# A change to a kernel

A Trainium2 kernel in raw Bass. Each change is traced through the code before it is run; then its result is given, and at the end why.

## The inputs

The reference program's inputs, by name, type and shape:

~~~text
L0_attn_x: float32 [4, 512, 512]
L0_attn_wq: float32 [512, 4096]
L0_attn_wk: float32 [512, 1024]
L0_attn_wv: float32 [512, 1024]
L0_attn_wo: float32 [4096, 512]
L0_ffn_weight: float32 [512, 512]
L0_ffn_scale_param: float32 [512]
L0_c: float32 [4, 512]
L0_wmod: float32 [512, 3072]
L1_attn_Wq: float32 [512, 512]
L1_attn_bq: float32 [512]
L1_attn_Wk: float32 [512, 512]
L1_attn_bk: float32 [512]
L1_attn_Wv: float32 [512, 512]
L1_attn_bv: float32 [512]
L1_attn_Wo: float32 [512, 512]
L1_attn_bo: float32 [512]
L1_ffn_route_w: float32 [8, 512]
L1_ffn_A: float32 [8, 16, 512]
L1_ffn_Bw: float32 [8, 512, 16]
L1_c: float32 [4, 512]
L1_wmod: float32 [512, 3072]
~~~

## The kernel

This version passes the check below. Parts that the changes do not touch are left out, as marked.

~~~python
from contextlib import ExitStack
import numpy as np
import concourse.bass as bass
from concourse import mybir
F32 = mybir.dt.float32
F32R = mybir.dt.float32r
BF16 = mybir.dt.bfloat16
I32 = mybir.dt.int32
ALU = mybir.AluOpType
ACT = mybir.ActivationFunctionType
AX = mybir.AxisListType
P = 128
B, T, D = 4, 512, 512
KT = D // P
HB = 2
NT = HB * T // P
TT = T // P
G, R0, HD = 8, 4, 128
H1, D1 = 32, 16
THRESH = 0.001
# ... lines 21 to 29 left out
    low, high = 1024 / 1.0, 1024 / 4.0
# ... lines 31 to 40 left out
    parts = [cos, sin * sign, np.eye(P), mask, ranks]
# ... lines 42 to 47 left out
    def sb(self, name, shape, dt=F32):
        return self.ctx.enter_context(self.nc.sbuf_tensor(f"{self.name}_{name}", shape, dt))
    def ps(self, name, shape):
        return self.ctx.enter_context(self.nc.psum_tensor(f"{self.name}_{name}", shape, F32))
    def sem(self, name):
        s = self.ctx.enter_context(self.nc.semaphore(f"{self.name}_{name}", num=FIRST_SEM + len(self.sems)))
        self.sems.append(s.num)
        return s
# ... lines 56 to 72 left out
        sp = st.sb("sp", [P, KT])
# ... lines 74 to 79 left out
        w_in = st.sem("w_in")
# ... lines 81 to 93 left out
            def _(sp_):
                for l, c in enumerate((a["c0T"], a["c1T"])):
                    sp_.dma_start(cT[:, :, l * B:(l + 1) * B],
                                  c.rearrange("(k p) b -> p k b", p=P)).then_inc(c_in, 16)
                for l, m in enumerate((a["wmod0"], a["wmod1"])):
                    sp_.dma_start(wm[l][:], m.rearrange("(k p) n -> p k n", p=P)).then_inc(wm_in[l], 16)
                sp_.wait_ge(gate_step, 5)
                sp_.dma_start(a["gates"].rearrange("g b d -> b g d"), gate[:]).then_inc(rows_out, 16)
                sp_.wait_ge(rows_out, 32)
            @block.scalar
            def _(act):
                act.dma_start(held.consts[:], a["tables"]).then_inc(const_in, 16)
                act.dma_start(w[:], a["w_sign"].rearrange("(k p) n -> p k n", p=P)).then_inc(w_in, 16)
                act.dma_start(sp[:], a["scale_param"]).then_inc(w_in, 16)
                act.wait_ge(c_in, 32)
                nc.scalar.activation(ec[:], cT[:], ACT.Exp, scale=-1.0).then_inc(c_exp, 1)
                act.wait_ge(gate_step, 6)
                act.dma_start(a["row_scale"].rearrange("(k p) -> p k", p=P), rs[:], allow_slow_non_contiguous=True).then_inc(rows_out, 16)
                act.wait_ge(const_in, 16)
# ... lines 113 to 182 left out
        turned = st.sem("turned")
# ... lines 184 to 187 left out
        w_in = st.sem("w_in")
# ... lines 189 to 258 left out
            def _(pe):
                for b in range(HB):
                    for j in range(TT):
                        pe.wait_ge(xn_done, b * TT + j + 1)
                        for k in range(KT):
                            mm = pe.transpose(pT[b * KT + k][:, j * P:(j + 1) * P], xn[:, b * TT + j, k * P:(k + 1) * P],
                                              held.ident)
                    mm.then_inc(turned, 1)
            @block.scalar
            def _(act):
                if weights:
                    act.wait_ge(w_in, 48)
                    for what, i in FIRST_PARTS:
                        weights.split_hi(what, i).then_inc(split_hi, 1)
                for i in range(HB * KT):
                    b, k = i // KT, i % KT
                    act.wait_ge(turned, b + 1)
                    nc.scalar.activation(hf[:, i, :], pT[i][:], ACT.Identity,
                                         bias=held.modh[:, layer, ci, k, b:b + 1],
                                         scale=held.modh[:, layer, ci + 1, k, b:b + 1]).then_inc(scaled, 1)
# ... lines 279 to 283 left out
            def _(dve):
                nc.vector.tensor_copy(held.modh[:].rearrange("p l c k b -> p (l c k) b"),
                                      held.modT[:].rearrange("p l c k b -> p (l c k) b")[:, :, bass.ds(half * HB, HB)]
                                      ).then_inc(done, 1)
class GroupWeights:
    def __init__(self, ctx, nc, a):
        sb = lambda n, s, dt=F32: ctx.enter_context(nc.sbuf_tensor(n, s, dt))
# ... lines 291 to 293 left out
        self.qh, self.ql = sb("wqh", [P, KT, QW], F32R), sb("wql", [P, KT, QW], F32R)
# ... lines 295 to 303 left out
    def parts(self, what, i):
        if what == "q":
            s = slice(i * HD, (i + 1) * HD)
            return self.raw_q[:, :, s], self.qh[:, :, s], self.ql[:, :, s]
        if what == "kv":
            return self.raw_kv[:, i], self.kvh[:, i], self.kvl[:, i]
        return self.raw_o[:, i], self.oh[:, i], self.ol[:, i]
    def split_hi(self, what, i):
        raw, hi, lo = self.parts(what, i)
        return self.nc.scalar.copy(hi, raw)
    def split_lo(self, what, i):
        raw, hi, lo = self.parts(what, i)
# ... lines 316 to 331 left out
NARROW = 192
# ... lines 333 to 349 left out
def stage_groups(nc, held, a, wts, g):
    QS = HD ** -0.5
    with Stage(nc, "gqa") as st:
# ... lines 353 to 358 left out
        qh = [st.sb(f"qh{i}", [P, T], F32R) for i in range(2)]
        ql = [st.sb(f"ql{i}", [P, T], F32R) for i in range(2)]
        rot = [st.sb(f"rot{i}", [P, T]) for i in range(2)]
        full = [st.sb(f"full{i}", [P, T]) for i in range(2)]
        prob = [st.sb(f"prob{i}", [P, 10 * P]) for i in range(2)]
        pth, ptl = st.sb("pth", [P, 10 * P], F32R), st.sb("ptl", [P, 10 * P], F32R)
# ... lines 365 to 370 left out
        pS = [st.ps(f"pS{i}", [P, T]) for i in range(3)]
        pT = [st.ps(f"pT{i}", [P, T]) for i in range(2)]
        pO, pW = st.ps("pO", [P, T]), st.ps("pW", [P, D])
# ... lines 374 to 378 left out
        s_full, max_done, exp_done = st.sem("s_full"), st.sem("max_done"), st.sem("exp_done")
        recip, normed = st.sem("recip"), st.sem("normed")
# ... lines 381 to 383 left out
        w_hi, w_lo = st.sem("w_hi"), st.sem("w_lo")
# ... lines 385 to 395 left out
        with nc.Block() as block:
            @block.sync
            def _(sp):
                after = [g + 1, (g + 2) % G]
                for i in range(GB):
                    if i:
                        sp.wait_ge(w_lo, last_split(("q", "kv"), i))
                    wts.load_qkv(sp, qkv_in, after[i])
                    sp.wait_ge(w_lo, last_split(("o",), i))
                    wts.load_o(sp, wo_in, after[i])
                sp.wait_ge(wo_in, 16 * GB)
            @block.tensor
            def _(pe):
# ... lines 409 to 414 left out
                def project(e):
# ... lines 416 to 424 left out
                    for k in range(KT):
                        if kind == "Q":
                            c = slice((i % R0) * HD, (i % R0 + 1) * HD)
                            wh, wl = wts.qh[:, k, c], wts.ql[:, k, c]
                        else:
                            w = int(kind == "V")
                            wh, wl = wts.kvh[:, w, k, :], wts.kvl[:, w, k, :]
                        for wp, hp in ((wh, hh), (wh, hl), (wl, hh)):
                            mm = pe.matmul(bank[e][:], wp, hp[:, k, t], start=(n == 0), stop=(n == 3 * KT - 1))
                            n += 1
                    mm.then_inc(proj_full, 1)
                def turn_values(u):
# ... lines 437 to 439 left out
                    for j in range(TT):
                        mm = pe.transpose(pT[1][:, j * P:(j + 1) * P], vt[:, j * P:(j + 1) * P], held.ident)
                    mm.then_inc(v_turned, 1)
                def scores(n):
# ... lines 444 to 446 left out
                    for s, tiles in enumerate(S_OF):
                        if n:
                            pe.wait_ge(exp_done, 3 * (n - 1) + s + 1)
                        for i in tiles:
                            w, c = (i + 1) * P, S_AT[i][1]
                            t = slice(i * P, (i + 1) * P)
                            wide = max(w, NARROW)
# ... lines 454 to 457 left out
                            mm = pe.matmul(pS[s][:, c + w - P:c + w], held.identb[:], held.maskb[:], start=False, stop=True)
                        mm.then_inc(s_full, 1)
                def turn(n, jobs):
                    for k, js in jobs:
# ... lines 462 to 467 left out
                        for j in js:
                            for i in range(j, TT):
                                c = (PT_OFF[j] + (i - j) * P) % T
                                mm = pe.transpose(pT[k % 2][:, c:c + P],
                                                  prob[n % 2][:, P_OFF[i] + j * P:P_OFF[i] + (j + 1) * P], held.ident)
                        mm.then_inc(pt_full, 1)
                def weigh(n):
# ... lines 475 to 481 left out
                    for j, k in ((0, 0), (1, 1), (3, 1), (2, 2)):
# ... lines 483 to 486 left out
                        for vp, pp in ((vh, pth), (vh, ptl), (vl, pth)):
                            mm = pe.matmul(pO[:, T - w:], vp[u % 2][:, v], pp[:, pc], start=(m == 0), stop=(m == 11))
                            m += 1
                    mm.then_inc(o_full, 1)
                def out_proj(d):
                    pair, i = d // TT, d % TT
# ... lines 493 to 501 left out
                    for h in (2 * pair, 2 * pair + 1):
                        for op, wp in ((oh, wts.oh), (oh, wts.ol), (ol, wts.oh)):
                            mm = pe.matmul(wbank(d)[:], op[h % 4][:, t], wp[:, h % R0, :], start=(m == 0), stop=(m == 5))
# ... lines 505 to 533 left out
            def _(act):
                def leave(e):
# ... lines 536 to 545 left out
                    scale = QS if kind == "Q" else 1.0
# ... lines 547 to 553 left out
                def exps(n):
                    r = n % 2
                    for s, tiles in enumerate(S_OF):
# ... lines 557 to 560 left out
                        for i in tiles:
                            w, c = (i + 1) * P, S_AT[i][1]
                            ins = nc.scalar.activation(prob[r][:, P_OFF[i]:P_OFF[i] + w], pS[s][:, c:c + w], ACT.Exp,
                                                       bias=nmax[r][:, i:i + 1], accum_out=den[r][:, i:i + 1])
# ... lines 565 to 572 left out
                def weight_his(n):
                    for what, i, group, user in SPLITS[n]:
                        if what != "o":
                            act.wait_ge(qkv_in, 32 * group)
                            act.wait_ge(proj_full, user + 1)
                        elif user is not None:
                            act.wait_ge(wo_in, 16 * group)
                            act.wait_ge(w_full, user + 1)
                        wts.split_hi(what, i).then_inc(w_hi, 1)
# ... lines 582 to 605 left out
            def _(dve):
                def leave(e):
# ... lines 608 to 612 left out
                    scale = QS if kind == "Q" else 1.0
                    nc.vector.scalar_tensor_tensor(full[r % 2][:], bank[e][:], scale, held.cosT, ALU.mult,
                                                   ALU.mult).then_inc(cosed, 1)
                def value_los(u):
                    dve.wait_ge(v_hi, u + 1)
                    nc.vector.tensor_tensor(vl[u % 2][:], pT[1][:], vh[u % 2][:].bitcast(F32), ALU.subtract).then_inc(v_lo, 1)
                def rope_parts(e):
# ... lines 620 to 624 left out
                    if kind == "Q" and i >= 2:
                        dve.wait_ge(s_full, 3 * (i - 1))
                    if kind == "K" and i >= 2:
                        dve.wait_ge(s_full, 3 * R0 * (i - 1))
                    dst = kh[i % 2] if kind == "K" else qh[i % 2]
                    nc.vector.tensor_copy(dst[:], full[r % 2][:]).then_inc(rope_hi, 1)
                def maxes(n):
                    r = n % 2
                    if n >= 2:
                        dve.wait_ge(exp_done, 3 * (n - 1))
                    for s, tiles in enumerate(S_OF):
                        dve.wait_ge(s_full, 3 * n + s + 1)
                        for i in tiles:
                            w, c = (i + 1) * P, S_AT[i][1]
                            nc.vector.tensor_reduce(nmax[r][:, i:i + 1], pS[s][:, c:c + w], AX.X, ALU.max,
                                                    negate=True).then_inc(max_done, 1)
                def pt_los(n, ks):
                    for k in ks:
                        dve.wait_ge(pt_hi, 3 * n + k + 1)
                        c, w = PT_CHUNK[k]
                        nc.vector.tensor_tensor(ptl[:, c:c + w], pT[k % 2][:, 0:w], pth[:, c:c + w].bitcast(F32),
                                                ALU.subtract).then_inc(pt_lo, 1)
                def norms(n):
                    dve.wait_ge(exp_done, 3 * n + 3)
                    nc.vector.reciprocal(rden[n % 2][:], den[n % 2][:]).then_inc(recip, 1)
                    dve.wait_ge(recip, n + 1)
                    for i in range(TT):
                        p = prob[n % 2][:, P_OFF[i]:P_OFF[i] + (i + 1) * P]
                        ins = nc.vector.tensor_scalar(p, p, rden[n % 2][:, i:i + 1], None, ALU.mult)
                    ins.then_inc(normed, 1)
# ... lines 655 to 669 left out
                for n in range(NH):
# ... lines 671 to 694 left out
                    nc.vector.tensor_tensor(ol[n % 4][:], pO[:], oh[n % 4][:].bitcast(F32), ALU.subtract).then_inc(o_lo, 1)
# ... lines 696 to 698 left out
            def _(pool):
                def rope(e):
# ... lines 701 to 705 left out
                    nc.gpsimd.tensor_tensor(rot[r % 2][:], rot[r % 2][:], held.sinT, ALU.mult).then_inc(sined, 1)
                    pool.wait_ge(sined, r + 1)
                    pool.wait_ge(cosed, r + 1)
                    nc.gpsimd.tensor_tensor(full[r % 2][:], full[r % 2][:], rot[r % 2][:], ALU.add).then_inc(roped, 1)
                def rope_lo_part(e):
# ... lines 711 to 715 left out
                    hi, lo = (kh[i % 2], kl[i % 2]) if kind == "K" else (qh[i % 2], ql[i % 2])
                    nc.gpsimd.tensor_tensor(lo[:], full[r % 2][:], hi[:].bitcast(F32), ALU.subtract).then_inc(rope_lo, 1)
# ... lines 718 to 724 left out
                for n in range(NH):
# ... lines 726 to 728 left out
                    for what, i, group, user in SPLITS[n]:
                        done += 1
                        pool.wait_ge(w_hi, done)
                        wts.split_lo(what, i).then_inc(w_lo, 1)
def stage_sign_ffn(nc, held, a):
    with Stage(nc, "ffn0") as st:
# ... lines 735 to 742 left out
        ps = [st.ps(f"ps{i}", [P, D]) for i in range(NT)]
        w_in, rs_in = st.sem("w_in"), st.sem("rs_in")
        negs, signs = st.sem("negs"), st.sem("signs")
        full, scaled, clipped, equal, zeroed, marked, put = (st.sem(n) for n in
                                                             ("full", "scaled", "clipped", "equal", "zeroed", "marked", "put"))
        with nc.Block() as block:
            @block.sync
            def _(sp):
                sp.dma_start(wT[:], a["w_signT"].rearrange("(k p) n -> p k n", p=P)).then_inc(w_in, 16)
                sp.dma_start(rs[:], a["row_scale"].rearrange("(o d) -> o d", o=1).to_broadcast([P, D])).then_inc(rs_in, 16)
            @block.tensor
            def _(pe):
                for j in range(NT):
                    pe.wait_ge(signs, KT)
                    for k in range(KT):
                        for n, hp in enumerate((held.hh, held.hl)):
                            mm = pe.matmul(ps[j][:], hp[:, k, j * P:(j + 1) * P], sgn[:, k, :],
                                           start=(k == 0 and n == 0), stop=(k == KT - 1 and n == 1))
                    mm.then_inc(full, 1)
            @block.vector
            def _(dve):
                dve.wait_ge(w_in, 16)
                for k in range(KT):
                    nc.vector.tensor_scalar(neg[:, k], wT[:, k], 0.0, None, ALU.is_lt).then_inc(negs, 1)
                for k in range(KT):
                    dve.wait_ge(negs, k + 1)
                    nc.vector.scalar_tensor_tensor(sgn[:, k], wT[:, k], 0.0, neg[:, k], ALU.is_gt, ALU.subtract).then_inc(signs, 1)
                dve.wait_ge(rs_in, 16)
                for j in range(NT):
                    dve.wait_ge(full, j + 1)
                    nc.vector.tensor_tensor(z[:, j], ps[j][:], rs[:], ALU.mult).then_inc(scaled, 1)
                    dve.wait_ge(scaled, j + 1)
                    nc.vector.tensor_tensor(same[:, j], z[:, j], z[:, j], ALU.is_equal).then_inc(equal, 1)
                    nc.vector.tensor_scalar(wild[:, j], z[:, j], 0.0, 0.0, ALU.mult, ALU.not_equal).then_inc(marked, 1)
                for j in range(NT):
                    dve.wait_ge(marked, j + 1)
                    dve.wait_ge(zeroed, j + 1)
                    nc.vector.copy_predicated(z[:, j], wild[:, j], clip[:, j]).then_inc(put, 1)
            @block.gpsimd
            def _(pool):
                for j in range(NT):
                    pool.wait_ge(scaled, j + 1)
                    nc.gpsimd.tensor_scalar(clip[:, j], z[:, j], LIMIT, -LIMIT, ALU.min, ALU.max).then_inc(clipped, 1)
                    pool.wait_ge(clipped, j + 1)
                    pool.wait_ge(equal, j + 1)
                    nc.gpsimd.tensor_tensor(clip[:, j], clip[:, j], same[:, j], ALU.mult).then_inc(zeroed, 1)
def split_weight(nc, pool, raw, hi, lo, step, before):
# ... lines 790 to 795 stand in the diff
        raw = st.sb("raw", [P, 3, KT, D])
# ... lines 797 to 818 stand in the diff
                for i, n in enumerate(("w1q", "w1k", "w1v")):
# ... lines 820 to 872 stand in the diff
    with Stage(nc, "zero") as st:
        zeroed = st.sem("zeroed")
# ... lines 875 to 1004 stand in the diff
        raw = st.sb("raw", [P, KT, D])
        at = st.sb("at", [P, 2, KT, HB * T])
        wh, wl = st.sb("wh", [P, KT, D], F32R), st.sb("wl", [P, KT, D], F32R)
        bo = st.sb("bo", [P, D])
        ps = [st.ps(f"ps{i}", [P, D]) for i in range(8)]
        w_in, b_in, w_split, summed, hi, lo, full, biased = (st.sem(n) for n in (
            "w_in", "b_in", "w_split", "summed", "hi", "lo", "full", "biased"))
        a_in = [st.sem(f"a_in{b}") for b in range(HB)]
        with nc.Block() as block:
            @block.sync
            def _(sp):
                sp.dma_start(raw[:], a["w1o"].rearrange("(k p) n -> p k n", p=P)).then_inc(w_in, 16)
                for b in range(HB):
                    for k in range(KT):
                        for u in range(2):
                            sp.dma_start(at[:, u, k, b * T:(b + 1) * T].rearrange("p (q t) -> p q t", q=4),
                                         a["attn"][b, :, u, k * P:(k + 1) * P, :].rearrange("q p t -> p q t")).then_inc(a_in[b], 16)
                sp.dma_start(bo[:], a["b1o"].rearrange("(o d) -> o d", o=1).to_broadcast([P, D])).then_inc(b_in, 16)
            @block.gpsimd
            def _(pool):
                pool.wait_ge(w_in, 16)
                for k in range(KT):
                    split_weight(nc, pool, raw[:, k], wh[:, k], wl[:, k], w_split, 2 * k)
            @block.tensor
            def _(pe):
                pe.wait_ge(w_split, 2 * KT)
                for j in range(NT):
                    pe.wait_ge(lo, (j // TT + 1) * KT)
                    for k in range(KT):
                        for i, (hp, wp) in enumerate(((hh, wh), (hh, wl), (hl, wh))):
                            mm = pe.matmul(ps[j][:], hp[:, k, j * P:(j + 1) * P], wp[:, k, :],
                                           start=(k == 0 and i == 0), stop=(k == KT - 1 and i == 2))
                    mm.then_inc(full, 1)
            @block.scalar
            def _(act):
                for i in range(HB * KT):
                    b, k = i // KT, i % KT
                    act.wait_ge(summed, i + 1)
                    nc.scalar.copy(hh[:, k, b * T:(b + 1) * T], at[:, 0, k, b * T:(b + 1) * T]).then_inc(hi, 1)
            @block.vector
            def _(dve):
                for i in range(HB * KT + 1):
                    if i < HB * KT:
                        b, k = i // KT, i % KT
                        dve.wait_ge(a_in[b], 32 * KT)
                        nc.vector.tensor_tensor(at[:, 0, k, b * T:(b + 1) * T], at[:, 0, k, b * T:(b + 1) * T],
                                                at[:, 1, k, b * T:(b + 1) * T], ALU.add).then_inc(summed, 1)
                    if i:
                        b, k = (i - 1) // KT, (i - 1) % KT
                        dve.wait_ge(hi, i)
                        nc.vector.tensor_tensor(hl[:, k, b * T:(b + 1) * T], at[:, 0, k, b * T:(b + 1) * T],
                                                hh[:, k, b * T:(b + 1) * T].bitcast(F32), ALU.subtract).then_inc(lo, 1)
                dve.wait_ge(b_in, 16)
                for j in range(NT):
                    dve.wait_ge(full, j + 1)
                    nc.vector.tensor_tensor(y[:, j, :], ps[j][:], bo[:], ALU.add).then_inc(biased, 1)
def stage_lora(nc, held, a, half):
    with Stage(nc, "ffn1") as st:
        x, hh, hl = held.x, held.hh, held.hl
        NA = NE * R1 + NE
# ... lines 1065 to 1069 left out
        top = st.sb("top", [P, NT, 1])
# ... lines 1071 to 1076 left out
        ps = [st.ps(f"ps{i}", [P, D]) for i in range(4)]
        pT = [st.ps(f"pT{i}", [P, T]) for i in range(2)]
        a_in, b_in, gate_in = st.sem("a_in"), st.sem("b_in"), st.sem("gate_in")
        w_split, h_full, h_left, pick, routed = (st.sem(n) for n in ("w_split", "h_full", "h_left", "pick", "routed"))
        turned, hi, lo, full, gated, added, stored = (st.sem(n) for n in ("turned", "hi", "lo", "full", "gated", "added", "stored"))
        with nc.Block() as block:
            @block.sync
            def _(sp):
                sp.dma_start(rawA[:, :, 0:NE * R1], a["loraAT"].rearrange("(k p) n -> p k n", p=P)).then_inc(a_in, 16)
                sp.dma_start(rawA[:, :, NE * R1:], a["routeT"].rearrange("(k p) n -> p k n", p=P)).then_inc(a_in, 16)
                sp.dma_start(rawB[:], a["loraBT"]).then_inc(b_in, 16)
                for b in range(HB):
                    sp.dma_start(gate[:, b, :], a["gates"][3, bass.ds(half * HB + b, 1), :].to_broadcast([P, D])).then_inc(gate_in, 16)
                for j in range(NT):
                    sp.wait_ge(added, j + 1)
                    sp.dma_start(a["out"][bass.ds(half * HB * T + j * P, P), :], x[:, j, :]).then_inc(stored, 16)
                sp.wait_ge(stored, 16 * NT)
            @block.gpsimd
            def _(pool):
                pool.wait_ge(a_in, 32)
                split_weight(nc, pool, rawA[:], ah[:], al[:], w_split, 0)
                pool.wait_ge(b_in, 16)
                split_weight(nc, pool, rawB[:], bh[:], bl[:], w_split, 2)
                for j in range(NT):
                    pool.wait_ge(gated, j + 1)
                    nc.gpsimd.tensor_tensor(x[:, j, :], x[:, j, :], yg[j % 2][:], ALU.add).then_inc(added, 1)
            @block.tensor
            def _(pe):
                pe.wait_ge(w_split, 2)
                for j in range(NT):
                    if j >= 4:
                        pe.wait_ge(h_left, j - 3)
                    for k in range(KT):
                        for i, (hp, wp) in enumerate(((hh, ah), (hh, al), (hl, ah))):
                            mm = pe.matmul(ps[j % 4][:, 0:NA], hp[:, k, j * P:(j + 1) * P], wp[:, k, :],
                                           start=(k == 0 and i == 0), stop=(k == KT - 1 and i == 2))
                    mm.then_inc(h_full, 1)
                pe.wait_ge(routed, 1)
                for b in range(HB):
                    for j in range(TT):
                        mm = pe.transpose(pT[b][:, j * P:(j + 1) * P], wt[:, b * TT + j, :], held.ident)
                    mm.then_inc(turned, 1)
                pe.wait_ge(w_split, 4)
                for j in range(NT):
                    pe.wait_ge(lo, j // TT + 1)
# ... lines 1122 to 1125 left out
                    for i, (wp, bp) in enumerate(((wth, bh), (wth, bl), (wtl, bh))):
                        mm = pe.matmul(ps[j % 4][:], wp[:, j * P:(j + 1) * P], bp[:], start=(i == 0), stop=(i == 2))
                    mm.then_inc(full, 1)
            @block.scalar
            def _(act):
                for j in range(NT):
                    act.wait_ge(h_full, j + 1)
                    nc.scalar.copy(hs[:, j, :], ps[j % 4][:, 0:NA]).then_inc(h_left, 1)
                for b in range(HB):
                    act.wait_ge(turned, b + 1)
                    nc.scalar.copy(wth[:, b * T:(b + 1) * T], pT[b][:]).then_inc(hi, 1)
            @block.vector
            def _(dve):
# ... lines 1139 to 1145 left out
                wide = [P, NT, NE]
                link(nc.vector.tensor_reduce(top[:], logits, AX.X, ALU.max))
                link(nc.vector.tensor_tensor(rank[:], logits, top[:].to_broadcast(wide), ALU.is_ge))
                for j in range(NT):
                    ins = nc.vector.tensor_tensor(route[:, j, :], rank[:, j, :], held.ranks, ALU.mult)
                link(ins)
                link(nc.vector.tensor_reduce(best[:], route[:], AX.X, ALU.max))
                link(nc.vector.tensor_tensor(rank[:], route[:], best[:].to_broadcast(wide), ALU.is_equal))
                link(nc.vector.tensor_tensor(route[:], rank[:], top[:].to_broadcast(wide), ALU.mult))
                for j in range(NT):
                    ins = nc.vector.tensor_tensor(wt[:, j, :].rearrange("p (e r) -> p e r", e=NE),
                                                  hs[:, j, 0:NE * R1].rearrange("p (e r) -> p e r", e=NE),
                                                  route[:, j, :].rearrange("p (e o) -> p e o", o=1).to_broadcast([P, NE, R1]), ALU.mult)
                ins.then_inc(routed, 1)
                for b in range(HB):
                    dve.wait_ge(hi, b + 1)
                    nc.vector.tensor_tensor(wtl[:, b * T:(b + 1) * T], pT[b][:], wth[:, b * T:(b + 1) * T].bitcast(F32),
                                            ALU.subtract).then_inc(lo, 1)
                dve.wait_ge(gate_in, 16 * HB)
                for j in range(NT):
                    dve.wait_ge(full, j + 1)
                    if j >= 2:
                        dve.wait_ge(added, j - 1)
                    nc.vector.tensor_tensor(yg[j % 2][:], ps[j % 4][:], gate[:, j // TT, :], ALU.mult).then_inc(gated, 1)
def build(nc, a):
    with ExitStack() as ctx:
        sb = lambda n, s, dt=F32: ctx.enter_context(nc.sbuf_tensor(n, s, dt))
# ... lines 1173 to 1184 left out
        def working(wctx, name):
            wsb = lambda n, s, dt=F32: wctx.enter_context(nc.sbuf_tensor(f"{name}_{n}", s, dt))
            held.y = wsb("y", [P, NT, D])
            held.hh, held.hl = wsb("hh", [P, KT, HB * T], F32R), wsb("hl", [P, KT, HB * T], F32R)
        with nc.Fori(0, B // HB) as half:
            stage_half_mod(nc, held, half)
            with ExitStack() as wctx:
                working(wctx, "first")
                with ExitStack() as gctx:
                    wts = GroupWeights(gctx, nc, a)
                    stage_norm(nc, held, a, 0, 0, half, weights=wts)
                    with nc.Fori(0, G // GB) as g:
                        stage_groups(nc, held, a, wts, g * GB)
                stage_norm(nc, held, a, 0, 1, half, residual=0)
# ... lines 1199 to 1205 stand in the diff
            with ExitStack() as wctx:
                working(wctx, "second")
                stage_attention_out(nc, held, a)
                stage_norm(nc, held, a, 1, 1, half, residual=2)
                stage_lora(nc, held, a, half)
def kernel(**inputs):
    import numpy as _np
    import concourse.bacc as _bacc
    from concourse import mybir as _mybir
    from concourse.bass_utils import run_bass_kernel_spmd as _run
    i = {k: _np.asarray(v) for k, v in inputs.items()}
    wq = i["L0_attn_wq"]
    dim_head = _np.arange(D).reshape(H1, D1).T.reshape(-1)
# ... lines 1219 to 1223 left out
        "w1q": i["L1_attn_Wq"][dim_head].T, "w1k": i["L1_attn_Wk"][dim_head].T, "w1v": i["L1_attn_Wv"].T,
        "w1o": i["L1_attn_Wo"].T[dim_head],
        "b1q": i["L1_attn_bq"][dim_head].reshape(KT, P).T, "b1k": i["L1_attn_bk"][dim_head].reshape(KT, P).T,
        "b1v": i["L1_attn_bv"].reshape(KT, P).T, "b1o": i["L1_attn_bo"],
        "routeT": i["L1_ffn_route_w"].T, "loraAT": i["L1_ffn_A"].reshape(NE * R1, D).T,
        "loraBT": i["L1_ffn_Bw"].transpose(0, 2, 1).reshape(NE * R1, D), "tables": tables(),
    }
    arrays = {f"in_{k}": _np.ascontiguousarray(v) for k, v in arrays.items()}
    nc = _bacc.Bacc("TRN2", target_bir_lowering=False, num_devices=1)
    a = {k[3:]: nc.dram_tensor(k, v.shape, _mybir.dt.from_np(v.dtype), kind="ExternalInput").ap() for k, v in arrays.items()}
# ... lines 1234 to 1241 stand in the diff
    return r.results[0]["out"].reshape(B, T, D)
~~~

## The check

Each version is built for the chip and then run in the instruction-level simulator with its race detector on. The run must end, and the outputs must be finite and agree with the reference within bounds. A version can fail by a data race, a semaphore race, a deadlock, NaN or inf, wrong values, a read of memory that it has not written, or a refusal by the build. The simulator fills memory that was never written with NaN and refuses most reads of bytes that still belong to an earlier tile. The race detector takes semaphore waits and drains, with what follows from them, as order. Queue order serves between TensorE's matmuls and transposes, except in the row-tile case below; on another engine it does not order a compute instruction's write after an earlier compute instruction's read, whatever the distance. It also counts as data races, when nothing orders them, two engines on one PSUM bank and 32-partition quadrant, reads included; two matmuls from different row tiles of one tiling mode into one bank and quadrant; and two Pool instructions in which different Q7 cores both read or both write the same 16 partitions, the cores being counted from each operand's start partition. A wait on an engine's compute instruction covers its earlier compute instructions. Most reads of SBUF or PSUM bytes last written under another tensor's name are refused, padding included.

## Change 1, to the kernel above

~~~diff
--- before.py
+++ after.py
@@ -790,6 +790,7 @@
     nc.gpsimd.tensor_copy(hi, raw).then_inc(step, 1)
     pool.wait_ge(step, before + 1)
     nc.gpsimd.tensor_tensor(lo, raw, hi, ALU.subtract).then_inc(step, 1)
+TQ = T // 4
 def stage_qkv(nc, held, a):
     with Stage(nc, "qkv") as st:
         hh, hl = held.hh, held.hl
@@ -797,22 +798,23 @@
         wh, wl = st.sb("wh", [P, 3, KT, D], F32R), st.sb("wl", [P, 3, KT, D], F32R)
         bias = st.sb("bias", [P, 3, KT])
         NB = 4
-        qf = [st.sb(f"qf{i}", [P, T]) for i in range(NB)]
-        qh = [st.sb(f"qh{i}", [P, T], F32R) for i in range(NB)]
-        ql = [st.sb(f"ql{i}", [P, T], F32R) for i in range(NB)]
-        ps = [st.ps(f"ps{i}", [P, T]) for i in range(4)]
+        rest = [st.sb(f"rest{i}", [P, T]) for i in range(NB)]
+        part = [st.sb(f"part{i}", [P, 4, 3, TQ], BF16) for i in range(NB)]
+        ps = [st.ps(f"ps{i}", [P, T]) for i in range(6)]
         w_in = [st.sem(f"w_in{i}") for i in range(3)]
         b_in = st.sem("b_in")
-        w_split, b_scaled, full, left, hi, lo = (st.sem(n) for n in ("w_split", "b_scaled", "full", "left", "hi", "lo"))
+        w_hi, w_lo, b_scaled, full, left, first, again, second, third, halved = (st.sem(n) for n in (
+            "w_hi", "w_lo", "b_scaled", "full", "left", "first", "again", "second", "third", "halved"))
         stored = [st.sem(f"stored{i}") for i in range(NB)]
         items = [(w, b, m) for w in range(3) for b in range(HB) for m in range(KT)]
-        dests = [[("qs", 0, 0), ("qs", 1, 1)],
-                 [("k1", 0, 0), ("k1", 1, 0), ("k2", 0, 1), ("k2", 1, 1)],
-                 [("vs", 0, 0), ("vs", 1, 1)]]
+        place = [(1, 2, 0), (0, 1, 2), (0, 1, 2)]
+        key_pairs = ((0, 1), (1, 0), (0, 2))
+        stores = [1, 6, 1]
         total, stored_by = [0] * NB, []
         for n, (w, b, m) in enumerate(items):
-            total[n % NB] += 16 * len(dests[w])
+            total[n % NB] += 16 * stores[w]
             stored_by.append(total[n % NB])
+        quarters = lambda buf: buf[:].rearrange("p (q t) -> p q t", q=4)
         with nc.Block() as block:
             @block.sync
             def _(sp):
@@ -820,53 +822,80 @@
                     sp.dma_start(raw[:, i], a[n].rearrange("(k p) n -> p k n", p=P)).then_inc(w_in[i], 16)
                     sp.dma_start(bias[:, i], a[("b1q", "b1k", "b1v")[i]]).then_inc(b_in, 16)
                 for n, (w, b, m) in enumerate(items):
-                    sp.wait_ge(lo, n + 1)
-                    for name, part, low in dests[w]:
-                        src = (ql if low else qh)[n % NB]
-                        sp.dma_start(a[name][b, :, part, m * P:(m + 1) * P, :].rearrange("q p t -> p q t"),
-                                     src[:].bitcast(F32).rearrange("p (q t) -> p q t", q=4)).then_inc(stored[n % NB], 16)
+                    sp.wait_ge(third, n + 1)
+                    rows = slice(m * P, (m + 1) * P)
+                    src = part[n % NB]
+                    if w == 1:
+                        for i, pair in enumerate(key_pairs):
+                            for u in range(2):
+                                sp.dma_start(a["ks"][b, i, :, u, rows, :].rearrange("q p t -> p q t"), src[:, :, pair[u]]
+                                             ).then_inc(stored[n % NB], 16)
+                    else:
+                        sp.dma_start(a["qs" if w == 0 else "vs"][b, :, :, rows, :].rearrange("q s p t -> p (q s) t"),
+                                     src[:].rearrange("p q s t -> p (q s) t")).then_inc(stored[n % NB], 16)
                 for i in range(NB):
                     sp.wait_ge(stored[i], total[i])
-            @block.gpsimd
-            def _(pool):
-                for w in range(3):
-                    pool.wait_ge(w_in[w], 16)
-                    for k in range(KT):
-                        split_weight(nc, pool, raw[:, w, k], wh[:, w, k], wl[:, w, k], w_split, 2 * (w * KT + k))
             @block.tensor
             def _(pe):
                 for n, (w, b, m) in enumerate(items):
-                    if n >= 4:
-                        pe.wait_ge(left, n - 3)
+                    if n >= 6:
+                        pe.wait_ge(first, n - 5)
                     for k in range(KT):
                         if b == 0 and m == 0:
-                            pe.wait_ge(w_split, 2 * (w * KT + k + 1))
+                            pe.wait_ge(w_lo, w * KT + k + 1)
                         t, c = slice(b * T, (b + 1) * T), slice(m * P, (m + 1) * P)
                         for i, (wp, hp) in enumerate(((wh, hh), (wh, hl), (wl, hh))):
-                            mm = pe.matmul(ps[n % 4][:], wp[:, w, k, c], hp[:, k, t],
+                            mm = pe.matmul(ps[n % 6][:], wp[:, w, k, c], hp[:, k, t],
                                            start=(k == 0 and i == 0), stop=(k == KT - 1 and i == 2))
                     mm.then_inc(full, 1)
             @block.scalar
             def _(act):
+                def weight_his(w):
+                    act.wait_ge(w_in[w], 16)
+                    for k in range(KT):
+                        nc.scalar.copy(wh[:, w, k], raw[:, w, k]).then_inc(w_hi, 1)
+                weight_his(0)
                 act.wait_ge(b_scaled, 1)
                 for n, (w, b, m) in enumerate(items):
+                    if n in (1, 9):
+                        weight_his(1 + n // 9)
                     act.wait_ge(full, n + 1)
                     if n >= NB:
-                        act.wait_ge(lo, n - NB + 1)
-                    nc.scalar.activation(qf[n % NB][:], ps[n % 4][:], ACT.Identity, bias=bias[:, w, m:m + 1],
-                                         scale=D1 ** -0.5 if w == 0 else 1.0).then_inc(left, 1)
+                        act.wait_ge(third, n - NB + 1)
+                        act.wait_ge(stored[n % NB], stored_by[n - NB])
+                    how = dict(bias=bias[:, w, m:m + 1], scale=D1 ** -0.5 if w == 0 else 1.0)
+                    nc.scalar.activation(rest[n % NB][:], ps[n % 6][:], ACT.Identity, **how).then_inc(left, 1)
+                    nc.scalar.activation(part[n % NB][:, :, place[w][0]], quarters(ps[n % 6]), ACT.Identity, **how).then_inc(first, 1)
             @block.vector
             def _(dve):
                 dve.wait_ge(b_in, 48)
                 nc.vector.tensor_scalar(bias[:, 0], bias[:, 0], D1 ** -0.5, None, ALU.mult).then_inc(b_scaled, 1)
-                for n in range(len(items)):
-                    dve.wait_ge(left, n + 1)
-                    if n >= NB:
-                        dve.wait_ge(stored[n % NB], stored_by[n - NB])
-                    nc.vector.tensor_copy(qh[n % NB][:], qf[n % NB][:]).then_inc(hi, 1)
-                    dve.wait_ge(hi, n + 1)
-                    nc.vector.tensor_tensor(ql[n % NB][:], qf[n % NB][:], qh[n % NB][:].bitcast(F32), ALU.subtract).then_inc(lo, 1)
-TQ = T // 4
+                for n, (w, b, m) in enumerate(items):
+                    r, pt = quarters(rest[n % NB]), part[n % NB]
+                    dve.wait_ge(first, n + 1)
+                    nc.vector.tensor_tensor(r, r, pt[:, :, place[w][0]], ALU.subtract).then_inc(again, 1)
+                    dve.wait_ge(again, n + 1)
+                    nc.vector.tensor_copy(pt[:, :, place[w][1]], r).then_inc(second, 1)
+            @block.gpsimd
+            def _(pool):
+                def weight_los(w):
+                    for k in range(KT):
+                        pool.wait_ge(w_hi, w * KT + k + 1)
+                        nc.gpsimd.tensor_tensor(wl[:, w, k], raw[:, w, k], wh[:, w, k].bitcast(F32), ALU.subtract).then_inc(w_lo, 1)
+                weight_los(0)
+                halves = 0
+                for n, (w, b, m) in enumerate(items):
+                    if n in (1, 9):
+                        weight_los(1 + n // 9)
+                    r, pt = quarters(rest[n % NB]), part[n % NB]
+                    pool.wait_ge(second, n + 1)
+                    if w < 2:
+                        nc.gpsimd.tensor_tensor(pt[:, :, place[w][2]], r, pt[:, :, place[w][1]], ALU.subtract).then_inc(third, 1)
+                    else:
+                        halves += 1
+                        nc.gpsimd.tensor_tensor(r, r, pt[:, :, place[w][1]], ALU.subtract).then_inc(halved, 1)
+                        pool.wait_ge(halved, halves)
+                        nc.gpsimd.tensor_scalar(pt[:, :, place[w][2]], r, 0.5, 1.0, ALU.mult, ALU.mult).then_inc(third, 1)
 NC_ = 8
 TC = TQ // NC_
 def stage_zero_diagonal(nc, bd):
@@ -875,130 +904,146 @@
         with nc.Block() as block:
             @block.vector
             def _(dve):
-                nc.vector.memset(bd[:, 0:64, :].bitcast(F32), 0.0).then_inc(zeroed, 1)
+                nc.vector.memset(bd[:, 0].bitcast(F32), 0.0).then_inc(zeroed, 1)
             @block.gpsimd
             def _(pool):
-                nc.gpsimd.memset(bd[:, 64:P, :].bitcast(F32), 0.0).then_inc(zeroed, 1)
+                nc.gpsimd.memset(bd[:, 1].bitcast(F32), 0.0).then_inc(zeroed, 1)
 def stage_head_attention(nc, a, bd, b):
     with Stage(nc, "heads") as st:
-        kk = st.sb("kk", [P, 2, H1, TQ], F32R)
+        kk = st.sb("kk", [P, 3, H1, TQ], BF16)
         prob = st.sb("prob", [P, TQ, H1])
         pt = st.sb("pt", [P, TQ, H1])
-        pth, ptl = st.sb("pth", [P, TQ, H1], F32R), st.sb("ptl", [P, TQ, H1], F32R)
+        pp = st.sb("pp", [P, 3, TQ, H1], BF16)
         o = st.sb("o", [P, H1, TQ])
         top = st.sb("top", [P, TQ, 1])
         den = st.sb("den", [P, TQ, 1])
         rden = st.sb("rden", [P, TQ, 1])
-        pS = [st.ps(f"pS{i}", [P, TC, H1]) for i in range(6)]
+        NS = 6
+        pS = [st.ps(f"pS{i}", [P, TC, H1]) for i in range(NS)]
         pO = [st.ps(f"pO{i}", [P, TC, H1]) for i in range(2)]
         q_in, k_in, v_in = st.sem("q_in"), st.sem("k_in"), st.sem("v_in")
-        s_full, top_done, shifted, exp_done, masked, summed, recip, normed, turned, hi, lo = (st.sem(n) for n in (
-            "s_full", "top_done", "shifted", "exp_done", "masked", "summed", "recip", "normed", "turned", "hi", "lo"))
+        s_full, top_done, shifted, exp_done, masked, summed, recip, normed, turned = (st.sem(n) for n in (
+            "s_full", "top_done", "shifted", "exp_done", "masked", "summed", "recip", "normed", "turned"))
+        first, rest, second, third = (st.sem(n) for n in ("first", "rest", "second", "third"))
         o_full, o_left, o_out = st.sem("o_full"), st.sem("o_left"), st.sem("o_out")
         ch = [slice(c * TC, (c + 1) * TC) for c in range(NC_)]
-        def load_queries(eng, q):
-            eng.dma_start(bd[32 * q:32 * q + 32, 32 * q:32 * q + 32, :].bitcast(F32),
-                          a["qs"][bass.ds(b, 1), q].rearrange("o u (d h) t -> (o u d) h t", h=H1)).then_inc(q_in, 16)
-        def load_values(eng, q):
+        def load_queries(eng, q, i):
+            s = (1, 0)[i]
+            eng.dma_start(bd[32 * q:32 * q + 32, i, 32 * q:32 * q + 32, :],
+                          a["qs"][bass.ds(b, 1), q, s:s + 2].rearrange("o u (d h) t -> (o u d) h t", h=H1)).then_inc(q_in, 16)
+        def load_values(eng, q, i):
             for u in range(2):
                 c = 32 * q + D1 * u
-                eng.dma_start(bd[32 * q:32 * q + 32, c:c + D1, :].bitcast(F32),
-                              a["vs"][bass.ds(b, 1), q, u].rearrange("o (g d) t -> (o g) d t", d=D1)).then_inc(v_in, 16)
+                eng.dma_start(bd[32 * q:32 * q + 32, i, c:c + D1, :],
+                              a["vs"][bass.ds(b, 1), q, 2 if i else u].rearrange("o (g d) t -> (o g) d t", d=D1)).then_inc(v_in, 16)
         with nc.Block() as block:
             @block.sync
             def _(sp):
-                for u, n in enumerate(("k1", "k2")):
-                    sp.dma_start(kk[:, u].bitcast(F32), a[n][bass.ds(b, 1)].rearrange("o q u (d h) t -> (o q u d) h t", h=H1)
+                for i in range(3):
+                    sp.dma_start(kk[:, i], a["ks"][bass.ds(b, 1), i].rearrange("o q u (d h) t -> (o q u d) h t", h=H1)
                                  ).then_inc(k_in, 16)
-                for q in (0, 2):
-                    load_queries(sp, q)
+                load_queries(sp, 0, 0)
+                load_queries(sp, 0, 1)
                 sp.wait_ge(s_full, NC_)
                 for q in (0, 2):
-                    load_values(sp, q)
+                    for i in range(2):
+                        load_values(sp, q, i)
                 sp.wait_ge(o_left, NC_)
                 sp.dma_start(a["attn"][bass.ds(b, 1)].rearrange("o q u (d h) t -> (o q u d) h t", h=H1), o[:]).then_inc(o_out, 16)
                 sp.wait_ge(o_out, 16)
             @block.tensor
             def _(pe):
-                pe.wait_ge(q_in, 64)
-                pe.wait_ge(k_in, 32)
+                pe.wait_ge(q_in, 128)
+                pe.wait_ge(k_in, 48)
                 for c in range(NC_):
-                    if c >= 6:
-                        pe.wait_ge(masked, c - 5)
-                    for i in range(TC):
-                        t = c * TC + i
-                        for u in range(2):
-                            mm = pe.matmul(pS[c % 6][:, i, :], bd[:, :, t], kk[:, u, :, t], start=(u == 0), stop=(u == 1))
+                    if c >= NS:
+                        pe.wait_ge(masked, c - NS + 1)
+                    for j in range(TC):
+                        t = c * TC + j
+                        for i, m in ((0, 0), (0, 1), (1, 2)):
+                            mm = pe.matmul(pS[c % NS][:, j, :], bd[:, i, :, t], kk[:, m, :, t], start=(m == 0), stop=(m == 2))
                     mm.then_inc(s_full, 1)
-                pe.wait_ge(v_in, 128)
+                pe.wait_ge(v_in, 256)
                 for c in range(NC_):
-                    pe.wait_ge(lo, c + 1)
+                    pe.wait_ge(third, c + 1)
                     if c >= 2:
                         pe.wait_ge(o_left, c - 1)
-                    for i in range(TC):
-                        t = c * TC + i
-                        for m, pp in enumerate((pth, ptl)):
-                            mm = pe.matmul(pO[c % 2][:, i, :], bd[:, :, t], pp[:, t, :], start=(m == 0), stop=(m == 1))
+                    for j in range(TC):
+                        t = c * TC + j
+                        for n, (i, m) in enumerate(((0, 0), (0, 1), (0, 2), (1, 0))):
+                            mm = pe.matmul(pO[c % 2][:, j, :], bd[:, i, :, t], pp[:, m, t, :], start=(n == 0), stop=(n == 3))
                     mm.then_inc(o_full, 1)
             @block.scalar
             def _(act):
-                for q in (1, 3):
-                    load_queries(act, q)
-                for c in range(NC_):
-                    act.wait_ge(shifted, c + 1)
-                    nc.scalar.activation(prob[:, ch[c], :], prob[:, ch[c], :], ACT.Exp).then_inc(exp_done, 1)
-                    if c == 5:
+                for q in (1, 2, 3):
+                    for i in range(2):
+                        load_queries(act, q, i)
+                def parts(c):
+                    act.wait_ge(turned, c + 1)
+                    nc.scalar.copy(pp[:, 0, ch[c], :], pt[:, ch[c], :]).then_inc(first, 1)
+                def more_parts(c):
+                    act.wait_ge(rest, c + 1)
+                    nc.scalar.copy(pp[:, 1, ch[c], :], pt[:, ch[c], :]).then_inc(second, 1)
+                for c in range(NC_ + 3):
+                    if c < NC_:
+                        act.wait_ge(shifted, c + 1)
+                        nc.scalar.activation(prob[:, ch[c], :], prob[:, ch[c], :], ACT.Exp).then_inc(exp_done, 1)
+                    if 2 <= c < NC_ + 2:
+                        parts(c - 2)
+                    if c == 3:
                         act.wait_ge(s_full, NC_)
                         for q in (1, 3):
-                            load_values(act, q)
-                    if c >= 2:
-                        act.wait_ge(turned, c - 1)
-                        nc.scalar.copy(pth[:, ch[c - 2], :], pt[:, ch[c - 2], :]).then_inc(hi, 1)
-                for c in (NC_ - 2, NC_ - 1):
-                    act.wait_ge(turned, c + 1)
-                    nc.scalar.copy(pth[:, ch[c], :], pt[:, ch[c], :]).then_inc(hi, 1)
+                            for i in range(2):
+                                load_values(act, q, i)
+                    if c >= 3:
+                        more_parts(c - 3)
                 for c in range(NC_):
                     act.wait_ge(o_full, c + 1)
                     nc.scalar.copy(o[:, :, ch[c]], pO[c % 2][:].rearrange("p t h -> p h t")).then_inc(o_left, 1)
             @block.vector
             def _(dve):
                 wide = [P, TC, H1]
-                def first(c):
+                def scores_down(c):
                     dve.wait_ge(s_full, c + 1)
-                    nc.vector.tensor_reduce(top[:, ch[c], :], pS[c % 6][:], AX.X, ALU.max).then_inc(top_done, 1)
+                    nc.vector.tensor_reduce(top[:, ch[c], :], pS[c % NS][:], AX.X, ALU.max).then_inc(top_done, 1)
                     dve.wait_ge(top_done, c + 1)
-                    nc.vector.tensor_tensor(prob[:, ch[c], :], pS[c % 6][:], top[:, ch[c], :].to_broadcast(wide),
+                    nc.vector.tensor_tensor(prob[:, ch[c], :], pS[c % NS][:], top[:, ch[c], :].to_broadcast(wide),
                                             ALU.subtract).then_inc(shifted, 1)
-                def second(c):
+                def threshold(c):
                     dve.wait_ge(exp_done, c + 1)
-                    nc.vector.scalar_tensor_tensor(prob[:, ch[c], :], pS[c % 6][:], THRESH, prob[:, ch[c], :],
+                    nc.vector.scalar_tensor_tensor(prob[:, ch[c], :], pS[c % NS][:], THRESH, prob[:, ch[c], :],
                                                    ALU.is_gt, ALU.mult).then_inc(masked, 1)
                     dve.wait_ge(masked, c + 1)
                     nc.vector.tensor_reduce(den[:, ch[c], :], prob[:, ch[c], :], AX.X, ALU.add).then_inc(summed, 1)
                     dve.wait_ge(summed, c + 1)
                     nc.vector.reciprocal(rden[:, ch[c], :], den[:, ch[c], :]).then_inc(recip, 1)
-                def third(c):
+                def turn(c):
                     dve.wait_ge(normed, c + 1)
                     nc.vector.transpose(pt[:, ch[c], :].rearrange("p t h -> p (t h)"),
                                         prob[:, ch[c], :].rearrange("p t h -> p (t h)")).then_inc(turned, 1)
-                for c in range(NC_ + 2):
+                def remainder(c):
+                    dve.wait_ge(first, c + 1)
+                    nc.vector.tensor_tensor(pt[:, ch[c], :], pt[:, ch[c], :], pp[:, 0, ch[c], :], ALU.subtract).then_inc(rest, 1)
+                for c in range(NC_ + 3):
                     if c < NC_:
-                        first(c)
-                    if 1 <= c <= NC_:
-                        second(c - 1)
-                    if c >= 2:
-                        third(c - 2)
+                        scores_down(c)
+                    if 1 <= c < NC_ + 1:
+                        threshold(c - 1)
+                    if 2 <= c < NC_ + 2:
+                        turn(c - 2)
+                    if c >= 3:
+                        remainder(c - 3)
             @block.gpsimd
             def _(pool):
-                for c in range(NC_ + 1):
+                for c in range(NC_ + 2):
                     if c < NC_:
                         pool.wait_ge(recip, c + 1)
                         nc.gpsimd.tensor_tensor(prob[:, ch[c], :], prob[:, ch[c], :], rden[:, ch[c], :].to_broadcast([P, TC, H1]),
                                                 ALU.mult).then_inc(normed, 1)
-                    if c:
-                        pool.wait_ge(hi, c)
-                        nc.gpsimd.tensor_tensor(ptl[:, ch[c - 1], :], pt[:, ch[c - 1], :], pth[:, ch[c - 1], :].bitcast(F32),
-                                                ALU.subtract).then_inc(lo, 1)
+                    if c >= 2:
+                        pool.wait_ge(second, c - 1)
+                        nc.gpsimd.tensor_tensor(pp[:, 2, ch[c - 2], :], pt[:, ch[c - 2], :], pp[:, 1, ch[c - 2], :],
+                                                ALU.subtract).then_inc(third, 1)
 def stage_attention_out(nc, held, a):
     with Stage(nc, "wo1") as st:
         y, hh, hl = held.y, held.hh, held.hl
@@ -1199,7 +1244,7 @@
                 stage_sign_ffn(nc, held, a)
                 stage_norm(nc, held, a, 1, 0, half, residual=1)
                 stage_qkv(nc, held, a)
-            with nc.sbuf_tensor("bd", [P, P, TQ], F32R) as bd:
+            with nc.sbuf_tensor("bd", [P, 2, P, TQ], BF16) as bd:
                 stage_zero_diagonal(nc, bd)
                 with nc.Fori(0, HB) as b:
                     stage_head_attention(nc, a, bd, b)
@@ -1234,8 +1279,8 @@
     a["out"] = nc.dram_tensor("out", (B * T, D), F32, kind="ExternalOutput").ap()
     a["gates"] = nc.dram_tensor("gates", (4, B, D), F32).ap()
     a["row_scale"] = nc.dram_tensor("row_scale", (D,), F32).ap()
-    for n in ("qs", "k1", "k2", "vs"):
-        a[n] = nc.dram_tensor(n, (HB, 4, 2, D, TQ), F32).ap()
+    for n, shape in (("qs", (HB, 4, 3, D, TQ)), ("ks", (HB, 3, 4, 2, D, TQ)), ("vs", (HB, 4, 3, D, TQ))):
+        a[n] = nc.dram_tensor(n, shape, BF16).ap()
     a["attn"] = nc.dram_tensor("attn", (HB, 4, 2, D, TQ), F32).ap()
     build(nc, a)
     r = _run(nc, [arrays], core_ids=[0])
~~~

### Trace

1. The hunks, in order.
- `TQ = T // 4` moves above `stage_qkv`.
- The `qf/qh/ql` buffers become `rest` (fp32) and `part` (bf16, [P,4,3,128]). `ps` goes from 4 to 6 banks. Semaphores are renamed, and `stores`, `place` and `key_pairs` are added.
- The sync stores go to `qs`, `ks` and `vs`. The Pool weight split becomes an ACT hi plus a Pool lo. ACT, DVE and Pool now form a three-part bf16 split.
- `stage_zero_diagonal` splits `bd` by its new axis.
- `stage_head_attention` gets bf16 `kk` and `pp`, two `bd` layers, new counts, and a four-engine pipeline.
- `bd` becomes [P,2,P,TQ] BF16. The DRAM scratch shapes and dtype change.

2. Names and space. `BF16` is defined at the top, and `TQ` is now defined before use. In qkv, three sets of 4 × 2 KiB were 24 KiB; now 8 KiB + 4 × 3072 B = 20 KiB. In heads, `kk` goes from 32 to 24 KiB, and the two fp32r parts (32 KiB) become `pp` at 24 KiB. `bd` is 2·128·128·2 = 65536 B, as 128·128·4 was. No growth. PSUM: qkv uses 6 banks, heads 6 + 2 = 8.

3. Weights in qkv. ACT copies `wh[:, w, k]` after `w_in[w]`. Pool waits `w_hi, w*KT + k + 1` and writes `wl`. PE waits `w_lo, w*KT + k + 1`, which carries the ACT write through Pool's wait. `1 + n // 9` gives w=1 at n=1 and w=2 at n=9, and these are used from n=8 and n=16. Could Pool at n=1 block ACT? It waits `w_hi` 8, which ACT issues before its own wait for `full` 2. No cycle.

4. PSUM reuse in qkv. At n=6 PE writes `ps[0]` after `first` ≥ 1. `first` comes from the second ACT read of that bank, and a wait on it covers the earlier `left` read. At n=23, `first` ≥ 18 covers item 17, which used bank 5. No other engine reads `ps`, so no bank conflict arises.

5. The split, one item. ACT writes `rest` and the first slot, then increments `first`. DVE waits `first`, subtracts in place, waits `again`, and writes the second slot. Pool waits `second` and writes the last slot. For w=2 Pool rewrites `r` after DVE's copy has finished reading it, waits `halved`, then writes. Its own count runs 1 to 8 over n=16..23. All are ordered by completion semaphores.

6. Buffer reuse at n=4. ACT waits `third` ≥ 1 and `stored[0]` ≥ 16. `third` covers Pool's last read of `rest[0]` and, through `second`, DVE's reads. `stored` covers the DMA's read of `part[0]`. For slot 0 the totals are 16, 32, 128, 224, 240, 256 at n=0,4,8,12,16,20. Could DMAs of two items mix in one count? Item n+4's store needs `third` n+5, which follows ACT's wait for the full earlier total; every wait is for a complete sum. The final sync waits demand 256 in each slot. Closed.

7. Key-store cost: `for i, pair` × `for u` is 6 DMAs, matching `stores = [1, 6, 1]`. The q and v store is a single [128,12,128] transfer. `q` stride 3·D·TQ and `s` stride D·TQ merge, and all three slots were written first.

8. Layout of queries. `place[0] = (1, 2, 0)` puts q1 in slot 1, q2 in slot 2, q3 in slot 0. `s = (1, 0)[i]` loads (q1,q2) into layer 0 and (q3,q1) into layer 1. `key_pairs` gives kk0=(k1,k2), kk1=(k2,k1), kk2=(k1,k3). The matmuls (0,0),(0,1),(1,2) sum q1k1+q2k2, q1k2+q2k1, q3k1+q1k3. The dropped terms are of third order. In the load, u stride 65536 equals 16·32·128, so `(o u d)` merges into 32 partitions.

9. Layout of values. Layer 0 holds v1 for u=0 and v2 for u=1; layer 1 holds `2 if i else u`, half of v3, in both. The pairs (0,0),(0,1),(0,2),(1,0) give v1·p + v3·p1/2 and v2·p + v3·p1/2. `stage_attention_out` adds the two u planes, so v3·p1 is whole. Scaling by 0.5 is exact barring underflow.

10. Counts in heads. Queries: 2 from sync, 6 from ACT, 8·16 = 128. Keys: 3·16 = 48. Values: 4 q × 2 layers × 2 u × 16 = 256. All match. Values overwrite the full 32×32 diagonal block in each layer after `s_full` ≥ 8, when no query matmul remains; the rest of `bd` is memset by the two engines, one layer each. The fp32 view of a bf16 layer has a contiguous even last dimension, 128 → 64.

11. Matmul flags. Scores start at m=0 and stop at m=2; outputs start at n=0 and stop at n=3. The Trainium skill's PSUM page says a starting matmul clears bits of the whole bank but not data. Earlier columns j are finished groups by then, so none is overwritten. The operands of each matmul are both bf16, at partition 0.

12. Deadlock at ACT's c=3, which waits `s_full` 8. PE's c=7 needs `masked` 2, from DVE's c=2 `threshold(1)`, needing `exp_done` 2. That DVE trip goes on to `turn(0)`, needing `normed` 1 from Pool's first trip. ACT's c=2 `parts(0)` needs `turned` 1. At c=3 ACT needs `shifted` 4 and `turned` 2, both issued by DVE's c=3 before `remainder(0)`. So the wait clears, and `more_parts(0)` finds `rest` 1.

13. Middle and last trips. Pool at c=2 does `normed` 3, then waits `second` 1 from ACT's c=3; DVE's c=4 needs only `normed` 3. DVE's c=5 needs `normed` 4, after Pool's `second` 1, and `exp_done` 5 from ACT's c=4; both follow. At the end DVE reaches `remainder(7)` at c=10, ACT `more_parts(7)` at c=10, and Pool at c=9 waits `second` 8. `third` reaches 8, the last value PE needs.

14. Races on `pt`. DVE writes it, ACT reads after `turned`, DVE subtracts after `first`, ACT reads after `rest`, Pool reads after `second`. Each slice c is written anew only in the next loop trip; the stage boundary is in left-out code. `pS[0]` at c=6 is rewritten after `masked` 1, behind both earlier DVE reads. `pO` is guarded by `o_left`.

15. Legality. DVE and Pool mix fp32 and bf16 inputs starting at partition 0, so no quadrant mismatch. Pool touches no PSUM. The narrow writes all go to SBUF, so the PSUM write-dtype rule is not met. No reduction writes bf16.

16. Weighing. No fault was found. The riskiest new access is ACT's rewrite of `part[n % NB]` while six key stores may read it; `act.wait_ge(stored[n % NB], stored_by[n - NB])` closes it. Remaining doubt lies in the size-changing `bitcast` and in score precision near `THRESH`, where three parts keep about fp32 accuracy. The forecast is a pass.

Verdict before the run: it passes the check (chance of passing: 84 in 100).

### Result

The version passed the check.

## Why change 1 passed

A near version deadlocked:

~~~text
DeadlockException: Deadlock detected!
simulate(): machine quiescent with 13 timeline(s) still parked — deadlock:
  Core 0: PE waits for SP, SP waits for ACT, ACT waits for PE.
  The program has branches, so an instruction said to be still to come may never run.
  Core 0: PE is stuck at I-5334 (EventSemaphore, just before kernel.py:974): heads_v_in (Sem162) is 128 and must be >= 256. SP I-4912 (DMACopy, kernel.py:937) adds 16 on each pass of its loop, and SP is stuck in that loop at I-7037; 7 more instructions would add to it.
  Core 0: SP is stuck at I-7037 (FusedRegOps, just before kernel.py:952): heads
~~~

From that version to this one:

~~~diff
--- before.py
+++ after.py
@@ -991,4 +991,9 @@
                     if 2 <= c < NC_ + 2:
                         parts(c - 2)
+                    if c == 3:
+                        act.wait_ge(s_full, NC_)
+                        for q in (1, 3):
+                            for i in range(2):
+                                load_values(act, q, i)
                     if c >= 3:
                         more_parts(c - 3)
~~~

The riskiest place is the count that PE demands before the output matmuls, `pe.wait_ge(v_in, 256)`. SP's value loads cover q 0 and 2: 2 quarters × 2 layers × 2 u = 8 DMAs, or 128. The other 128 come only from ACT's block under `if c == 3:`, which loops `for q in (1, 3)`.

The near version lacks exactly that block. Its message shows the missing half: `heads_v_in` "is 128 and must be >= 256". PE then never raises `o_full`, which ACT needs before `o_left`. SP is parked at I-7037, likely at `sp.wait_ge(o_left, NC_)`, since the message is cut off there. This fits the printed cycle PE, SP, ACT.

Position matters too, because the block itself waits `act.wait_ge(s_full, NC_)`. The last scores chunk, c = 7, needs `masked` 2. DVE gives that in `threshold(1)` once `exp_done` is 2, and ACT issued that exponential at c = 1. So at c = 3 the wait can clear, and the loads begin after every query matmul has finished with `bd`. The rule, a wait must be reachable by the increments still to come, comes from the code and the message.

On a chip. No chip run of this version is shown, and a pass in the simulator leaves that open.

The trace in hindsight. The forecast was right. Step 10 decided it by counting 4 × 2 × 2 × 16 = 256 for `v_in`, and step 12 showed that ACT's wait at c = 3 clears. One false statement, in step 13: "DVE's c=4 needs only `normed` 3". That trip also waits `s_full` 5, `exp_done` 4 and `first` 2; ACT supplies the last two at c = 3, before the `second` 1 that Pool awaits, so no cycle results. Step 16 named ACT's rewrite of `part` as riskiest; the `stored` wait that closes it is a real guard but not the one the near run exercised. Step 14 rested its stage boundary on left-out code. The pass settles in the simulator the open doubts on the `bitcast` view and on precision near `THRESH`.

To carry over. When a change multiplies the DMAs behind one semaphore and shares them between two queues, add up each queue's increments against the awaited total, and trace that any wait placed before one queue's share can clear from work already issued.
